# A change to a kernel

A Trainium2 kernel in raw Bass. Each change is traced through the code before it is run; then its result is given, and at the end why.

## The inputs

The reference program's inputs, by name, type and shape:

~~~text
x: float32 [16, 256, 256]
ctx_1024: float32 [16, 256, 256]
g_xattn: float32 [1]
g_ffn: float32 [1]
L0_xattn_W_kv: float32 [512, 256]
L0_xattn_b_kv: float32 [512]
L0_xattn_W_out: float32 [256, 256]
L0_xattn_b_out: float32 [256]
L0_ffn_gate_w: float32 [8, 256]
L0_ffn_w1: float32 [8, 256, 1024]
L0_ffn_w2: float32 [8, 1024, 256]
~~~

## The kernel

This version passes the check below. Parts that the changes do not touch are left out, as marked.

~~~python
from contextlib import ExitStack
import concourse.bass as bass
from concourse import mybir
def flamingo_gated_block_kernel(nc, x, ctx_in, g_xattn, g_ffn, W_kv, b_kv, W_out, b_out, gate_w, w1, w2, out):
    fp32 = mybir.dt.float32
    bf16 = mybir.dt.bfloat16
    f32r = mybir.dt.float32r
    u32 = mybir.dt.uint32
    ALU = mybir.AluOpType
    ACT = mybir.ActivationFunctionType
    AX = mybir.AxisListType
    B, T, D = x.shape
    E, _, F = w1.shape
    P = 128
    H = 16
    DK = D // H
    CAP = 2 * T // E
    G = 4
    BG = B // G
    J = T // P
    TG = BG * J
    DC = D // P
    FC = F // P
    PR = BG // 2
    EARLY, LATE, ROUTING = (11, 11), (12, 13), (4, 12)
    HV, HP = max(LATE), H - min(ROUTING)
    EPS = 1e-5
    Q = 4
    FQ = F // Q
    NT = G * TG
    NE = G * E
    LAG = 3
    XB = 6
    N0 = E + LAG
    R0 = BG * E
    R2 = J * R0
    n1 = NT - N0 + 1
    gl = G - 1
    routing = lambda s: s % TG == 2 and s > TG
    heads = lambda t: ROUTING if routing(t) else LATE if t >= N0 - 1 else EARLY
    assert 2 * CAP == P and TG == E and BG == 4 and n1 == NE - E - 2
    x_t = x.rearrange("b (j p) c -> (b j) p c", p=P)
    c_t = ctx_in.rearrange("b (j p) c -> (b j) p c", p=P)
# ... lines 44 to 47 left out
    w1x_d = nc.dram_tensor("w1_parts", [E * Q, P, 2, DC, FQ], fp32).ap()
    xn_d = [nc.dram_tensor(f"xn_scratch{g}", [TG * P, D], fp32).ap() for g in range(G)]
    es = ExitStack()
    with es:
        def sb(name, shape, dt=fp32):
            return es.enter_context(nc.sbuf_tensor(name, shape, dt))
        def sb_overlaid(first, second):
            with nc.sbuf_tensor(*first) as one:
                pass
            return one, sb(*second)
        def sem(name):
            return es.enter_context(nc.semaphore(name))
        def sems(name, k):
            return [sem(f"{name}{i}") for i in range(k)]
        ident = sb("ident", [P, P])
        minus_ident = sb("minus_ident", [P, P], f32r)
        ones_b = sb("ones_b", [3, P], bf16)
        neg_half = sb("neg_half", [P, 2])
# ... lines 66 to 72 left out
        xt = sb("xt", [P, XB, D])
# ... lines 74 to 86 left out
        S = sb("S", [P, H * DK])
        Sc = sb("Sc", [P, H * DK])
# ... lines 89 to 93 left out
        x2 = sb("x2", [P, 2, D])
        x_junk = sb("x_junk", [P, D])
        x_sum = sb("x_sum", [P, 1])
        x_mean = sb("x_mean", [P, 2])
        x_square = sb("x_square", [P, 1])
        x_shift = sb("x_shift", [P, 1])
        eps = sb("eps", [P, 1])
# ... lines 101 to 103 left out
        x2_mean = sb("x2_mean", [P, 2])
        x2_shift = sb("x2_shift", [P, 1])
        ve = sb("ve", [P, 2])
        rs = sb("rs", [P, 2])
        xn = sb("xn", [P, 2, D])
        xnT = sb("xnT", [P, DC, P])
        lg = sb("lg", [P, J, BG, E])
# ... lines 111 to 129 left out
        w1in, w1s = sb_overlaid(("w1in", [P, Q, 2, DC, FQ], fp32), ("w1s", [P, Q, 2, DC, FQ], f32r))
        w2l, w2s = sb_overlaid(("w2l", [P, 2, FC, D], f32r), ("w2s", [P, 2, FC, D], fp32))
        w1raw = sb("w1raw", [P, 2, Q, DC, FQ])
        w2h = sb("w2h", [P, FC, D], f32r)
        hp0 = sb("hp0", [P, FC, BG * CAP], f32r)
        hh = [hp0[:, :, :], hp1[:, 0:FC * BG * CAP].rearrange("p (f n) -> p f n", f=FC)]
        ys = sb("ys", [P, 2, PR, D])
        bank = [es.enter_context(nc.psum_tensor(f"bank{i}", [P, 512], fp32)) for i in range(8)]
        KV, S0, S1, HB, YB, XT = bank[0:2], bank[2], bank[3], bank[4:6], bank[6], bank[7]
        LB = HB + [YB, XT]
        rest_loaded = sem("rest_loaded")
        setup_loaded, setup_b, gates_loaded, gates_tanh = sem("setup_loaded"), sem("setup_b"), sem("gates_loaded"), sem("gates_tanh")
        ident_ready, consts_ready, base_ready = sem("ident_ready"), sem("consts_ready"), sem("base_ready")
        setup_t, setup_ev = sem("setup_t"), sem("setup_ev")
        bias_rows, bias_step, bias_moved = sem("bias_rows"), sem("bias_step"), sem("bias_moved")
        grec_ready, eps_ready, ve_set, shift_ready = sem("grec_ready"), sem("eps_ready"), sem("ve_set"), sem("shift_ready")
        shift2_ready = sem("shift2_ready")
        x_loaded, c_loaded = sems("x_loaded", XB), sems("c_loaded", 2)
        ctT_psum, ctT_ready, kv_psum, kvs_ready = sem("ctT_psum"), sem("ctT_ready"), sem("kv_psum"), sem("kvs_ready")
        x_step, vex_ready, x2_step, ve_ready, rs_ready = (
            sem("x_step"), sem("vex_ready"), sem("x2_step"), sem("ve_ready"), sem("rs_ready"))
        q_ready, xn_ready = sem("q_ready"), sem("xn_ready")
        prodv_s, prodp_s, tree_s = sem("prodv_s"), sem("prodp_s"), sem("tree_s")
        Sv_done, Sp_done, mx_done, Sc_ready, E_ready, den_done, rden_done = (
            sem("Sv_done"), sem("Sp_done"), sem("mx_done"), sem("Sc_ready"), sem("E_ready"), sem("den_done"), sem("rden_done"))
        cov_done, cop_done, con_ready = sem("cov_done"), sem("cop_done"), sem("con_ready")
        coT_psum, coT_ready, wo_psum, x2_ready = sem("coT_psum"), sem("coT_ready"), sem("wo_psum"), sem("x2_ready")
# ... lines 157 to 168 left out
        raw_loaded, high_made, low_psum, low_made, parts_stored = (
            [sems("raw_even", Q), sems("raw_odd", Q)], sem("high_made"), sem("low_psum"), sem("low_made"), sems("parts_stored", Q))
# ... lines 171 to 175 left out
        def _(sp):
            def load_x(t):
                if t >= XB:
                    sp.wait_ge(x2_ready, t - XB + 1)
                sp.dma_start(xt[:, t % XB, :], x_t[t]).then_inc(x_loaded[t % XB], 16)
            def load_c(t):
                if t >= 2:
                    sp.wait_ge(ctT_psum, t - 1)
                sp.dma_start(ct[:, t % 2, :], c_t[t]).then_inc(c_loaded[t % 2], 16)
            def store_x2(t):
                sp.wait_ge(x2_ready, t + 1)
                sp.dma_start(o_t[t], x2[:, t % 2, :]).then_inc(x2_stored[t % 2], 16)
            def store_xn(t):
                sp.wait_ge(xn_ready, t + 1)
                sp.dma_start(xn_d[t // TG][P * (t % TG):P * (t % TG) + P, :], xn[:, t % 2, :]).then_inc(xn_stored[t % 2], 16)
            def load_w1(n, k):
                if n > 0:
                    sp.wait_ge(h_psum, Q * (n - 1) + k + 1)
                sp.dma_start(w1in[:, k], w1x_d[Q * (n % E) + k]).then_inc(w1_loaded[k], 16)
            def load_raw(e, k):
                if e > 1:
                    sp.wait_ge(low_psum, Q * (e - 2) + k + 1)
                sp.dma_start(w1raw[:, e % 2, k], w1_q[e, k]).then_inc(raw_loaded[e % 2][k], 16)
            def store_parts(e, k):
                sp.wait_ge(low_made, Q * e + k + 1)
                sp.dma_start(w1x_d[Q * e + k], w1s[:, k].bitcast(fp32)).then_inc(parts_stored[k], 16)
            def load_w2(n):
                if n >= 2:
                    sp.wait_ge(y_psum, 2 * (n - 1))
                sp.dma_start(w2s[:, n % 2, :, :], w2_d[n % E]).then_inc(w2_loaded[n % 2], 16)
# ... lines 206 to 228 left out
            for s in range(NT):
                n = s - N0
                if s + 3 < NT:
                    load_c(s + 3)
                if s == N0 - 1:
                    for k in range(Q):
                        sp.wait_ge(parts_stored[k], 16 * E)
                        load_w1(0, k)
                if 0 <= n and n + 1 < NE:
                    for k in range(2):
                        load_w1(n + 1, k)
                if s + 4 < NT:
                    load_x(s + 4)
                if s < E:
                    for k in range(2):
                        store_parts(s, k)
                        if s + 2 < E:
                            load_raw(s + 2, k)
                if 2 <= s <= NT + 1:
                    store_xn(s - 2)
                if s < E:
                    for k in range(2, Q):
                        store_parts(s, k)
                        if s + 2 < E:
                            load_raw(s + 2, k)
                if 0 <= n and n + 1 < NE:
                    for k in range(2, Q):
                        load_w1(n + 1, k)
# ... lines 257 to 277 left out
        def _(pool):
            def share(heads, in0, in1, dst, n_tree, done, root=None):
                full = [P, heads, DK, DK]
                in0, in1 = in0.unsqueeze(1).broadcast_to(full), in1.unsqueeze(2).broadcast_to(full)
                pv = prod_p[:, 0:heads * DK * DK].rearrange("p (h a b) -> p h a b", a=DK, b=DK)
                pool.tensor_tensor(pv, in0, in1, ALU.mult).then_inc(prodp_s, 1)
                if root is not None:
                    rsqrt(root)
                pool.wait_ge(prodp_s, n_tree + 1)
                src = prod_p[:, 0:heads * DK * DK].rearrange("p (r b) -> p r b", b=DK)
                for k, buf in enumerate((tree_a, tree_b, tree_c)):
                    w = DK >> (k + 1)
                    nxt = buf[:, 0:heads * DK * w].rearrange("p (r b) -> p r b", b=w)
                    pool.tensor_tensor(nxt, src[:, :, 0:w], src[:, :, w:2 * w], ALU.add).then_inc(tree_s, 1)
                    pool.wait_ge(tree_s, 3 * n_tree + k + 1)
                    src = nxt
                pool.tensor_tensor(dst.rearrange("p (r b) -> p r b", b=1), src[:, :, 0:1], src[:, :, 1:2], ALU.add).then_inc(done, 1)
            def rsqrt(n):
                if n < NT:
                    pool.wait_ge(vex_ready, n + 1)
                if n >= 3:
                    pool.wait_ge(ve_ready, n - 2)
                if n >= 1:
                    pool.wait_ge(q_ready, min(n, NT))
                if n >= 4:
                    pool.wait_ge(xn_ready, n - 3)
                pool.tensor_tensor(rs[:, :], ve[:, :], neg_half[:, :], ALU.pow).then_inc(rs_ready, 1)
            def scores(t):
                hk = heads(t)[0]
                qi = q[:, t % 2, :].rearrange("p (h d) -> p h d", d=DK)[:, hk:H, :]
                Kv = kvs[:, t % 2, 0:D].rearrange("p (t d) -> p t d", d=DK)
                pool.wait_ge(q_ready, t + 1)
                pool.wait_ge(kvs_ready, t + 1)
                if t > 0:
                    pool.wait_ge(Sc_ready, t)
                share(H - hk, Kv, qi, S[:, hk * DK:H * DK], 2 * t, Sp_done, t + 1 if routing(t) else None)
            def values(t):
                hc = heads(t)[1]
                Vv = kvs[:, t % 2, D:2 * D].rearrange("p (d t) -> p d t", t=DK)
                Ev = Ex[:, :].rearrange("p (h t) -> p h t", t=DK)[:, hc:H, :]
                pool.wait_ge(E_ready, t + 1)
                if t > 0:
                    pool.wait_ge(con_ready, t)
                share(H - hc, Vv, Ev, co[:, hc * DK:H * DK], 2 * t + 1, cop_done)
            def gather(n):
                g, e = n // E, n % E
                if e == 0:
                    pool.wait_ge(ids_ready, 2 * (g + 1))
                    for stored in xn_stored:
                        pool.wait_ge(stored, 16 * (TG // 2) * (g + 1))
                if n >= 2:
                    pool.wait_ge(xt_psum, n - 1)
                for p in range(PR):
                    pool.indirect_dma_start(out=xg[:, n % 2, p, :], out_offset=None, in_=xn_d[g][:, :],
                                            in_offset=bass.IndirectOffsetOnAxis(ap=ids[:, g % 2, p * E + e:p * E + e + 1], axis=0)
                                            ).then_inc(xg_loaded[n % 2][p], 16)
            def add_rows(n):
                g, e = n // E, n % E
                if e == 0:
                    for stored in x2_stored:
                        pool.wait_ge(stored, 16 * (TG // 2) * (g + 1))
                for p in range(PR):
                    pool.wait_ge(y_ready, 2 * n + p + 1)
                    if n > 0:
                        pool.wait_ge(added[p], 16 * n)
                    pool.indirect_dma_start(out=out_rows[:, :],
                                            out_offset=bass.IndirectOffsetOnAxis(ap=ids[:, g % 2, p * E + e:p * E + e + 1], axis=0),
                                            in_=ys[:, n % 2, p, :], in_offset=None, element_offset=g * TG * P * D,
                                            compute_op=ALU.add).then_inc(added[p], 16)
            def rows_in(s):
                m = s - E - 1
                if m >= 0 and m % E != 0 and m < NE:
                    gather(m)
            def first_rows_in(s):
                m = s - E - 2
                if m >= 0 and m % E == 0 and m < NE:
                    gather(m)
            def rows_out(s):
                if 0 <= s - N0 - 2 < NE:
                    add_rows(s - N0 - 2)
# ... lines 358 to 374 left out
            for s in range(NT):
                scores(s)
                if not routing(s):
                    rsqrt(s + 1)
                rows_out(s)
                first_rows_in(s)
                if not routing(s):
                    rows_in(s)
                values(s)
                if routing(s):
                    rows_in(s)
            rsqrt(NT + 1)
            gather(n1 + 1)
            rsqrt(NT + 2)
            add_rows(n1 - 3)
            add_rows(n1 - 2)
            gather(n1 + 2)
# ... lines 392 to 400 left out
        def _(dve):
            def wait_apart(sem, value):
                dve.wait_ge(sem, value)
                dve.memset(spare[:, :], 0.0)
            def products(heads, in0, in1, dst, n, done):
                full = [P, heads, DK, DK]
                in0, in1 = in0.unsqueeze(1).broadcast_to(full), in1.unsqueeze(2).broadcast_to(full)
                pv = prod_v[:, 0:heads * DK * DK].rearrange("p (h a b) -> p h a b", a=DK, b=DK)
                dve.tensor_tensor(pv, in0, in1, ALU.mult).then_inc(prodv_s, 1)
                dve.wait_ge(prodv_s, n + 1)
                dve.tensor_reduce(dst, prod_v[:, 0:heads * DK * DK].rearrange("p (r b) -> p r b", b=DK), axis=AX.X, op=ALU.add).then_inc(done, 1)
            def residual(t):
                dve.wait_ge(wo_psum, t + 1)
                if t >= 2:
                    dve.wait_ge(x2_stored[t % 2], 16 * (t // 2))
                dve.scalar_tensor_tensor(x2[:, t % 2, :], S0[:, 0:D], tanh_g[:, 0:1], xt[:, t % XB, :],
                                         ALU.mult, ALU.add).then_inc(x2_ready, 1)
            def tile(t):
                hk, hc = heads(t)
                kvp = KV[t % 2]
                row_max, row_rec = kvp[:, 0:H], kvp[:, H:2 * H]
                Kp = kvp[:, 0:D].rearrange("p (t d) -> p t d", d=DK)
                Vp = kvp[:, D:2 * D].rearrange("p (d t) -> p d t", t=DK)
                qi = q[:, t % 2, :].rearrange("p (h d) -> p h d", d=DK)[:, 0:hk, :]
                Ev = Ex[:, :].rearrange("p (h t) -> p h t", t=DK)
                dve.wait_ge(kvs_ready, t + 1)
                dve.wait_ge(q_ready, t + 1)
                products(hk, Kp, qi, S[:, 0:hk * DK], 2 * t, Sv_done)
                if routing(t):
                    choose_tokens(t // TG - 1)
                dve.wait_ge(Sp_done, t + 1)
                dve.wait_ge(Sv_done, t + 1)
                Sv = S[:, :].rearrange("p (h t) -> p h t", t=DK)
                dve.reduce_max(row_max, Sv, AX.X).then_inc(mx_done, 1)
                dve.wait_ge(mx_done, t + 1)
                if t > 0:
                    dve.wait_ge(E_ready, t)
                dve.tensor_tensor(Sc[:, :].rearrange("p (h t) -> p h t", t=DK), Sv,
                                  row_max.unsqueeze(2).broadcast_to([P, H, DK]), ALU.subtract).then_inc(Sc_ready, 1)
                if t > 0:
                    residual(t - 1)
                if routing(t):
# ... lines 443 to 462 left out
            def gate_start(g):
                dve.wait_ge(lg_ready, TG * (g + 1))
                dve.reduce_max(gmx, v8(lg), AX.X).then_inc(gstep, 1)
                dve.wait_ge(gstep, 3 * g + 1)
                dve.tensor_tensor(v8(lgs), v8(lg), bc(gmx), ALU.subtract).then_inc(gstep, 1)
# ... lines 468 to 474 left out
            def take_probs(g):
                dve.wait_ge(prT_psum, g + 1)
                dve.tensor_copy(work[:, :], XT[0:R2, 0:P]).then_inc(work_ready, 1)
                wait_apart(work_ready, g + 1)
                if g > 0:
                    dve.wait_ge(route_psum, g)
# ... lines 481 to 509 left out
            def choose_tokens(g):
                take_probs(g)
                top_rounds(g, range(CAP // 8))
                lists_out(g)
# ... lines 514 to 527 left out
            def low_tokens(n):
                dve.wait_ge(xh_ready, n + 1)
                dve.tensor_tensor(xin[:, n % 2, 1].rearrange("p c n -> p (c n)"), XT[:, :],
                                  xin[:, n % 2, 0].rearrange("p c n -> p (c n)").bitcast(fp32), ALU.subtract).then_inc(xin_ready, 1)
# ... lines 532 to 587 left out
        def _(act):
            def copy(dst, src, done):
                act.activation(dst, src, ACT.Copy).then_inc(done, 1)
            def take_ctT(t):
                act.wait_ge(ctT_psum, t + 1)
                copy(ctT[:, :, :].rearrange("p c t -> p (c t)"), S0[:, 0:D], ctT_ready)
            def take_kv(t):
                act.wait_ge(kv_psum, t + 1)
                if t >= 2:
                    act.wait_ge(cop_done, t - 1)
                copy(kvs[:, t % 2, :], KV[t % 2][:, :], kvs_ready)
            def exponentials(t):
                act.wait_ge(Sc_ready, t + 1)
                if t > 0:
                    act.wait_ge(cov_done, t)
                    act.wait_ge(cop_done, t)
                act.activation(Ex[:, :], Sc[:, :], ACT.Exp, scale=DK ** -0.5).then_inc(E_ready, 1)
            def take_coT(t):
                act.wait_ge(coT_psum, t + 1)
                copy(coT[:, :, :].rearrange("p c t -> p (c t)"), S1[:, 0:D], coT_ready)
            def x_stats(t):
                act.wait_ge(x_loaded[t % XB], 16 * (t // XB) + 16)
                act.activation(x_junk[:, :], xt[:, t % XB, :], ACT.Copy, accum_out=x_sum[:, :]).then_inc(x_step, 1)
                act.wait_ge(x_step, 3 * t + 1)
                act.activation(x_mean[:, t % 2:t % 2 + 1], x_sum[:, :], ACT.Copy, scale=-1.0 / D).then_inc(x_step, 1)
                act.wait_ge(x_step, 3 * t + 2)
                act.activation(x_junk[:, :], xt[:, t % XB, :], ACT.Square, bias=x_mean[:, t % 2:t % 2 + 1],
                               accum_out=x_square[:, :]).then_inc(x_step, 1)
                act.wait_ge(x_step, 3 * t + 3)
                if t > 0:
                    act.wait_ge(rs_ready, t)
                act.activation(ve[:, 0:1], x_square[:, :], ACT.Identity, bias=eps[:, :], scale=1.0 / D).then_inc(vex_ready, 1)
            def x2_stats(t):
                act.wait_ge(x2_ready, t + 1)
                act.activation(x_junk[:, :], x2[:, t % 2, :], ACT.Copy, accum_out=x2_sum[:, :]).then_inc(x2_step, 1)
                act.wait_ge(x2_step, 3 * t + 1)
                act.activation(x2_mean[:, t % 2:t % 2 + 1], x2_sum[:, :], ACT.Copy, scale=-1.0 / D).then_inc(x2_step, 1)
                act.wait_ge(x2_step, 3 * t + 2)
                act.activation(x_junk[:, :], x2[:, t % 2, :], ACT.Square, bias=x2_mean[:, t % 2:t % 2 + 1],
                               accum_out=x2_square[:, :]).then_inc(x2_step, 1)
                act.wait_ge(x2_step, 3 * t + 3)
                act.wait_ge(rs_ready, t + 3)
                act.activation(ve[:, 1:2], x2_square[:, :], ACT.Identity, bias=eps[:, :], scale=1.0 / D).then_inc(ve_ready, 1)
            def make_q(t):
                act.wait_ge(rs_ready, t + 1)
                act.activation(x_shift[:, :], x_mean[:, t % 2:t % 2 + 1], ACT.Copy, scale=rs[:, 0:1]).then_inc(shift_ready, 1)
                act.wait_ge(shift_ready, t + 1)
                if t >= 2:
                    act.wait_ge(Sv_done, t - 1)
                    act.wait_ge(Sp_done, t - 1)
                act.activation(q[:, t % 2, :], xt[:, t % XB, :], ACT.Identity, bias=x_shift[:, :], scale=rs[:, 0:1]).then_inc(q_ready, 1)
            def make_xn(t):
                act.wait_ge(rs_ready, t + 4)
                act.activation(x2_shift[:, :], x2_mean[:, t % 2:t % 2 + 1], ACT.Copy, scale=rs[:, 1:2]).then_inc(shift2_ready, 1)
                act.wait_ge(shift2_ready, t + 1)
                if t >= 2:
                    act.wait_ge(xnT_psum, t - 1)
                    act.wait_ge(xn_stored[t % 2], 16 * (t // 2))
                act.activation(xn[:, t % 2, :], x2[:, t % 2, :], ACT.Identity, bias=x2_shift[:, :], scale=rs[:, 1:2]).then_inc(xn_ready, 1)
            def take_xnT(t):
                act.wait_ge(xnT_psum, t + 1)
                copy(xnT[:, :, :].rearrange("p c t -> p (c t)"), S1[:, 0:D], xnT_ready)
            def take_logits(t):
                act.wait_ge(lg_psum, t + 1)
                i = t % TG
                copy(lg[:, i % J, i // J, :], S1[:, D:D + E], lg_ready)
            def gate_exp(g):
                act.wait_ge(gstep, 3 * g + 2)
                act.activation(pe_[:, :, :, :].rearrange("p j b e -> p (j b e)"),
                               lgs[:, :, :, :].rearrange("p j b e -> p (j b e)"), ACT.Exp).then_inc(gexp_ready, 1)
            def take_xh(n):
                act.wait_ge(xt_psum, n + 1)
                copy(xin[:, n % 2, 0].rearrange("p c n -> p (c n)"), XT[:, :], xh_ready)
            def gelu(n, k):
                act.wait_ge(h_psum, Q * n + k + 1)
                act.activation(hT[:, n % 2, 2 * k:2 * k + 2, :].rearrange("p f n -> p (f n)"), HB[k % 2][:, :], ACT.Gelu).then_inc(h_ready, 1)
# ... lines 664 to 673 left out
            def make_high(e, k):
                act.wait_ge(raw_loaded[e % 2][k], 16 * (e // 2 + 1))
                if e > 0:
                    act.wait_ge(parts_stored[k], 16 * e)
                copy(w1s[:, k, 0], w1raw[:, e % 2, k], high_made)
            def take_low(e, k):
                act.wait_ge(low_psum, Q * e + k + 1)
                copy(w1s[:, k, 1], LB[k][:, :].rearrange("p (c f) -> p c f", c=DC), low_made)
            for a in range(DC):
                rows = W_kv[2 * P * a:2 * P * (a + 1), :].rearrange("(n two) c -> two n c", two=2)
                for kv in range(2):
# ... lines 685 to 703 left out
            make_q(0)
            take_ctT(1)
            x_stats(1)
            for s in range(N0 - 1):
                if s > 0:
                    take_coT(s - 1)
                take_kv(s + 1)
                if s < E:
                    make_high(s, 0)
                    make_high(s, 1)
                exponentials(s)
                if s < E:
                    take_low(s, 0)
                    take_low(s, 1)
                make_q(s + 1)
                if s >= 2:
                    make_xn(s - 2)
                if s < E:
                    make_high(s, 2)
                    make_high(s, 3)
                x_stats(s + 2)
                if s >= 2:
                    take_xnT(s - 2)
                if s < E:
                    take_low(s, 2)
                    take_low(s, 3)
                if s >= 2:
                    take_logits(s - 2)
                if routing(s + 1):
                    gate_exp(s // TG - 1)
                take_ctT(s + 2)
                if s >= 1:
                    x2_stats(s - 1)
            for s in range(N0 - 1, NT):
                n = s - N0
                if routing(s):
# ... lines 740 to 743 left out
                    take_coT(s - 1)
                    take_kv(s + 1)
                    make_xn(s - 2)
                    x_stats(s + 2)
                    make_q(s + 1)
                    act.activation(exp_warm[:, :], tanh_g[:, 0:1], ACT.Exp)
                    take_xnT(s - 2)
# ... lines 751 to 768 left out
                exponentials(s)
                take_xh(n + 1)
                make_xn(s - 2)
                if s + 2 < NT:
                    x_stats(s + 2)
                if routing(s + 1):
                    make_q(s + 1)
                take_xnT(s - 2)
# ... lines 777 to 825 left out
        def _(pe):
            def transposes(dst, src, n):
                for c in range(n):
                    ins = pe.transpose(dst[:, P * c:P * (c + 1)], src[:, P * c:P * (c + 1)], ident[:, :])
                return ins
            def ctx_transposes(t):
                pe.wait_ge(c_loaded[t % 2], 16 * (t // 2) + 16)
                if 2 <= t <= N0:
                    pe.wait_ge(ctT_ready, t)
                    pe.wait_ge(x2_ready, t - 2)
                elif t > N0:
                    pe.wait_ge(x2_ready, t - 2)
                transposes(S0, ct[:, t % 2, :], DC).then_inc(ctT_psum, 1)
            def project_kv(t):
                pe.wait_ge(ctT_ready, t + 1)
                if t >= 2:
                    pe.wait_ge(cov_done, t - 1)
                for c in range(DC):
                    pe.matmul(KV[t % 2][:, :], ctT[:, c, :], wkvT[:, c, :], start=(c == 0), stop=False)
                if t == 0:
                    pe.wait_ge(bias_step, 5)
                    for k in range(3):
                        ins = pe.matmul(KV[0][:, :], ones_b[0:1, :], bias_pc[0:1, k, 0:2 * D], start=False, stop=(k == 2))
                    ins.then_inc(kv_psum, 1)
                    return
                if t == 1:
                    pe.wait_ge(bias_moved, 3 * 16)
                pe.matmul(KV[t % 2][:, :], ones_b[:, :], bias_b[:, 0:2 * D], start=False, stop=True).then_inc(kv_psum, 1)
            def co_transposes(t):
                pe.wait_ge(con_ready, t + 1)
                if t >= 2:
                    pe.wait_ge(lg_ready, t - 1)
                transposes(S1, con[:, :], DC).then_inc(coT_psum, 1)
            def project_out(t):
                pe.wait_ge(coT_ready, t + 1)
                for c in range(DC):
                    pe.matmul(S0[:, 0:D], coT[:, c, :], woT[:, c, :], start=(c == 0), stop=False)
                pe.matmul(S0[:, 0:D], ones_b[:, :], bias_b[:, 2 * D:3 * D], start=False, stop=True).then_inc(wo_psum, 1)
            def xn_transposes(t):
                pe.wait_ge(xn_ready, t + 1)
                if t == NT - 1:
                    pe.wait_ge(lg_ready, t)
                transposes(S1, xn[:, t % 2, :], DC).then_inc(xnT_psum, 1)
            def logits(t):
                pe.wait_ge(xnT_ready, t + 1)
                for c in range(DC):
                    ins = pe.matmul(S1[:, D:D + E], xnT[:, c, :], gwT[:, c, :], start=(c == 0), stop=(c == DC - 1))
                ins.then_inc(lg_psum, 1)
            def prob_transposes(g):
                pe.wait_ge(pr_ready, g + 1)
                pe.wait_ge(xin_ready, E * g if g < gl else n1 + 1)
                pe.transpose(XT[0:R2, 0:P], pr[:, :, :, :].rearrange("p j b e -> p (j b e)"), ident[:, :]).then_inc(prT_psum, 1)
            def route_columns(g):
                pe.wait_ge(lists_ready, 2 * (g + 1))
                pe.wait_ge(xin_ready, E * g)
                for v in range(2):
                    ins = pe.matmul(XT[:, T + R0 * v:T + R0 * (v + 1)], lists2[:, v].rearrange("r b s -> r (b s)"),
                                    ident[0:R0, 0:R0], start=True, stop=True)
                ins.then_inc(route_psum, 1)
# ... lines 885 to 896 left out
            def hidden(n, k):
                pe.wait_ge(w1_loaded[k], 16 * (n + 1))
                if k == 0:
                    pe.wait_ge(xin_ready, n + 1)
                if 4 * n + k >= 2:
                    pe.wait_ge(h_ready, 4 * n + k - 1)
                terms = [(c, w, x_) for c in range(DC) for w, x_ in ((0, 0), (0, 1), (1, 0))]
                for f in range(2):
                    for m, (c, w, x_) in enumerate(terms):
                        ins = pe.matmul(HB[k % 2][:, D * f:D * (f + 1)], w1in[:, k, w, c, P * f:P * (f + 1)].bitcast(f32r),
                                        xin[:, n % 2, x_, c, :], start=(m == 0), stop=(m == len(terms) - 1))
                ins.then_inc(h_psum, 1)
            def outputs(n, p):
# ... lines 910 to 921 left out
                for f in range(FC):
# ... lines 923 to 929 left out
                    ins = pe.matmul(dst, hl[:, n % 2, f, cols], w2h[:, f, :], start=False, stop=(f == FC - 1))
                ins.then_inc(y_psum, 1)
            def low_part(e, k):
                pe.wait_ge(high_made, Q * e + k + 1)
                if e > 0:
                    pe.wait_ge(low_made, Q * (e - 1) + k + 1)
                pe.matmul(LB[k][:, :], ident[:, :], w1raw[:, e % 2, k].rearrange("p c f -> p (c f)"), start=True, stop=False)
                pe.matmul(LB[k][:, :], minus_ident[:, :], w1s[:, k, 0].rearrange("p c f -> p (c f)"),
                          start=False, stop=True).then_inc(low_psum, 1)
            pe.wait_ge(ident_ready, 2)
            ctx_transposes(0)
            pe.wait_ge(setup_loaded, 4 * 16)
            for c in range(DC):
# ... lines 943 to 954 left out
            pe.wait_ge(setup_ev, 2 * DC)
            pe.wait_ge(minus_ready, 1)
            for s in range(N0 - 1):
                if s > 0:
                    co_transposes(s - 1)
                project_kv(s + 1)
                if s > 0:
                    project_out(s - 1)
                if s < E:
                    for k in range(2):
                        low_part(s, k)
                if s >= 2:
                    xn_transposes(s - 2)
                if s < E:
                    for k in range(2, Q):
                        low_part(s, k)
                if s >= 2:
                    logits(s - 2)
                ctx_transposes(s + 2)
            pe.wait_ge(low_made, Q * E)
            for s in range(N0 - 1, NT):
                n = s - N0
                if n >= 0 and s + 1 < NT:
                    ctx_transposes(s + 1)
                if routing(s):
                    prob_transposes(s // TG - 1)
                if n >= 0:
                    hidden(n, 0)
                    hidden(n, 1)
                co_transposes(s - 1)
# ... lines 985 to 1044 left out
_INS = ['x', 'ctx_1024', 'g_xattn', 'g_ffn', 'L0_xattn_W_kv', 'L0_xattn_b_kv', 'L0_xattn_W_out', 'L0_xattn_b_out',
        'L0_ffn_gate_w', 'L0_ffn_w1', 'L0_ffn_w2']
_OUTS = [((16, 256, 256), 'float32')]
def kernel(**inputs):
# ... lines 1049 to 1054 left out
    for name in _INS:
        a = _np.ascontiguousarray(inputs[name])
        arrays[f"in_{name}_dram"] = a
        args.append(nc.dram_tensor(f"in_{name}_dram", a.shape, _mybir.dt.from_np(a.dtype), kind="ExternalInput").ap())
    for i, (shape, dtype) in enumerate(_OUTS):
        dt = _mybir.dt.from_np(_np.dtype(dtype))
        args.append(nc.dram_tensor(f"out_{i}_dram", shape, dt, kind="ExternalOutput").ap())
# ... lines 1062 to 1066 left out
~~~

## The check

Each version is built for the chip and then run in the instruction-level simulator with its race detector on. The run must end, and the outputs must be finite and agree with the reference within bounds. A version can fail by a data race, a semaphore race, a deadlock, NaN or inf, wrong values, a read of memory that it has not written, or a refusal by the build. The simulator fills memory that was never written with NaN and refuses most reads of bytes that still belong to an earlier tile. The race detector takes semaphore waits and drains, with what follows from them, as order. Queue order serves between TensorE's matmuls and transposes, except in the row-tile case below; on another engine it does not order a compute instruction's write after an earlier compute instruction's read, whatever the distance. It also counts as data races, when nothing orders them, two engines on one PSUM bank and 32-partition quadrant, reads included; two matmuls from different row tiles of one tiling mode into one bank and quadrant; and two Pool instructions in which different Q7 cores both read or both write the same 16 partitions, the cores being counted from each operand's start partition. A wait on an engine's compute instruction covers its earlier compute instructions. Most reads of SBUF or PSUM bytes last written under another tensor's name are refused, padding included.

## Change 1, to the kernel above

~~~diff
--- before.py
+++ after.py
@@ -22,7 +22,8 @@
     DC = D // P
     FC = F // P
     PR = BG // 2
-    EARLY, LATE, ROUTING = (11, 11), (12, 13), (4, 12)
+    START, EARLY, LATE, FIRST_ROUTING, ROUTING = (11, 11), (12, 11), (12, 13), (9, 8), (4, 12)
+    HR = 8
     HV, HP = max(LATE), H - min(ROUTING)
     EPS = 1e-5
     Q = 4
@@ -37,7 +38,11 @@
     n1 = NT - N0 + 1
     gl = G - 1
     routing = lambda s: s % TG == 2 and s > TG
-    heads = lambda t: ROUTING if routing(t) else LATE if t >= N0 - 1 else EARLY
+    summed = lambda t: 0 < t < N0
+    heads = lambda t: (START if t == 0 else FIRST_ROUTING if t == N0 - 1 else EARLY if t < N0 - 1 else
+                       ROUTING if routing(t) else LATE)
+    Sc_count = lambda t: t + 1 + min(t, N0 - 1)
+    quarters = lambda s: [divmod(i, Q) for i in range(3 * s, min(3 * s + 3, Q * E))]
     assert 2 * CAP == P and TG == E and BG == 4 and n1 == NE - E - 2
     x_t = x.rearrange("b (j p) c -> (b j) p c", p=P)
     c_t = ctx_in.rearrange("b (j p) c -> (b j) p c", p=P)
@@ -94,7 +99,8 @@
         x2 = sb("x2", [P, 2, D])
         x_junk = sb("x_junk", [P, D])
         x_sum = sb("x_sum", [P, 1])
-        x_mean = sb("x_mean", [P, 2])
+        sum_max = sb("sum_max", [P, HR])
+        x_mean = sb("x_mean", [P, 4])
         x_square = sb("x_square", [P, 1])
         x_shift = sb("x_shift", [P, 1])
         eps = sb("eps", [P, 1])
@@ -104,7 +110,7 @@
         x2_mean = sb("x2_mean", [P, 2])
         x2_shift = sb("x2_shift", [P, 1])
         ve = sb("ve", [P, 2])
-        rs = sb("rs", [P, 2])
+        rs = sb("rs", [P, 2, 2])
         xn = sb("xn", [P, 2, D])
         xnT = sb("xnT", [P, DC, P])
         lg = sb("lg", [P, J, BG, E])
@@ -131,12 +137,13 @@
         w2l, w2s = sb_overlaid(("w2l", [P, 2, FC, D], f32r), ("w2s", [P, 2, FC, D], fp32))
         w1raw = sb("w1raw", [P, 2, Q, DC, FQ])
         w2h = sb("w2h", [P, FC, D], f32r)
-        hp0 = sb("hp0", [P, FC, BG * CAP], f32r)
+        hp0, prod_s = sb_overlaid(("hp0", [P, FC, BG * CAP], f32r), ("prod_s", [P, DK * HR * DK], fp32))
         hh = [hp0[:, :, :], hp1[:, 0:FC * BG * CAP].rearrange("p (f n) -> p f n", f=FC)]
         ys = sb("ys", [P, 2, PR, D])
         bank = [es.enter_context(nc.psum_tensor(f"bank{i}", [P, 512], fp32)) for i in range(8)]
         KV, S0, S1, HB, YB, XT = bank[0:2], bank[2], bank[3], bank[4:6], bank[6], bank[7]
-        LB = HB + [YB, XT]
+        LB = HB + [XT]
+        SP = YB[:, 0:HR * DK]
         rest_loaded = sem("rest_loaded")
         setup_loaded, setup_b, gates_loaded, gates_tanh = sem("setup_loaded"), sem("setup_b"), sem("gates_loaded"), sem("gates_tanh")
         ident_ready, consts_ready, base_ready = sem("ident_ready"), sem("consts_ready"), sem("base_ready")
@@ -150,6 +157,7 @@
             sem("x_step"), sem("vex_ready"), sem("x2_step"), sem("ve_ready"), sem("rs_ready"))
         q_ready, xn_ready = sem("q_ready"), sem("xn_ready")
         prodv_s, prodp_s, tree_s = sem("prodv_s"), sem("prodp_s"), sem("tree_s")
+        prods_ready, sums_psum = sem("prods_ready"), sem("sums_psum")
         Sv_done, Sp_done, mx_done, Sc_ready, E_ready, den_done, rden_done = (
             sem("Sv_done"), sem("Sp_done"), sem("mx_done"), sem("Sc_ready"), sem("E_ready"), sem("den_done"), sem("rden_done"))
         cov_done, cop_done, con_ready = sem("cov_done"), sem("cop_done"), sem("con_ready")
@@ -191,6 +199,8 @@
             def load_w1(n, k):
                 if n > 0:
                     sp.wait_ge(h_psum, Q * (n - 1) + k + 1)
+                if n < E:
+                    sp.wait_ge(parts_stored[k], 16 * (n + 1))
                 sp.dma_start(w1in[:, k], w1x_d[Q * (n % E) + k]).then_inc(w1_loaded[k], 16)
             def load_raw(e, k):
                 if e > 1:
@@ -232,25 +242,22 @@
                     load_c(s + 3)
                 if s == N0 - 1:
                     for k in range(Q):
-                        sp.wait_ge(parts_stored[k], 16 * E)
                         load_w1(0, k)
                 if 0 <= n and n + 1 < NE:
                     for k in range(2):
                         load_w1(n + 1, k)
                 if s + 4 < NT:
                     load_x(s + 4)
-                if s < E:
-                    for k in range(2):
-                        store_parts(s, k)
-                        if s + 2 < E:
-                            load_raw(s + 2, k)
+                for e, k in quarters(s)[0:1]:
+                    store_parts(e, k)
+                    if e + 2 < E:
+                        load_raw(e + 2, k)
                 if 2 <= s <= NT + 1:
                     store_xn(s - 2)
-                if s < E:
-                    for k in range(2, Q):
-                        store_parts(s, k)
-                        if s + 2 < E:
-                            load_raw(s + 2, k)
+                for e, k in quarters(s)[1:3]:
+                    store_parts(e, k)
+                    if e + 2 < E:
+                        load_raw(e + 2, k)
                 if 0 <= n and n + 1 < NE:
                     for k in range(2, Q):
                         load_w1(n + 1, k)
@@ -295,13 +302,13 @@
             def rsqrt(n):
                 if n < NT:
                     pool.wait_ge(vex_ready, n + 1)
-                if n >= 3:
-                    pool.wait_ge(ve_ready, n - 2)
-                if n >= 1:
-                    pool.wait_ge(q_ready, min(n, NT))
                 if n >= 4:
-                    pool.wait_ge(xn_ready, n - 3)
-                pool.tensor_tensor(rs[:, :], ve[:, :], neg_half[:, :], ALU.pow).then_inc(rs_ready, 1)
+                    pool.wait_ge(ve_ready, n - 3)
+                if n >= 2:
+                    pool.wait_ge(q_ready, min(n - 1, NT))
+                if n >= 6:
+                    pool.wait_ge(xn_ready, n - 5)
+                pool.tensor_tensor(rs[:, n % 2, :], ve[:, :], neg_half[:, :], ALU.pow).then_inc(rs_ready, 1)
             def scores(t):
                 hk = heads(t)[0]
                 qi = q[:, t % 2, :].rearrange("p (h d) -> p h d", d=DK)[:, hk:H, :]
@@ -309,8 +316,8 @@
                 pool.wait_ge(q_ready, t + 1)
                 pool.wait_ge(kvs_ready, t + 1)
                 if t > 0:
-                    pool.wait_ge(Sc_ready, t)
-                share(H - hk, Kv, qi, S[:, hk * DK:H * DK], 2 * t, Sp_done, t + 1 if routing(t) else None)
+                    pool.wait_ge(Sc_ready, Sc_count(t - 1))
+                share(H - hk, Kv, qi, S[:, hk * DK:H * DK], 2 * t, Sp_done, 1 if t == 0 else t + 2 if routing(t) else None)
             def values(t):
                 hc = heads(t)[1]
                 Vv = kvs[:, t % 2, D:2 * D].rearrange("p (d t) -> p d t", t=DK)
@@ -375,7 +382,7 @@
             for s in range(NT):
                 scores(s)
                 if not routing(s):
-                    rsqrt(s + 1)
+                    rsqrt(s + 2)
                 rows_out(s)
                 first_rows_in(s)
                 if not routing(s):
@@ -383,9 +390,9 @@
                 values(s)
                 if routing(s):
                     rows_in(s)
-            rsqrt(NT + 1)
+            rsqrt(NT + 2)
             gather(n1 + 1)
-            rsqrt(NT + 2)
+            rsqrt(NT + 3)
             add_rows(n1 - 3)
             add_rows(n1 - 2)
             gather(n1 + 2)
@@ -409,6 +416,17 @@
                 dve.tensor_tensor(pv, in0, in1, ALU.mult).then_inc(prodv_s, 1)
                 dve.wait_ge(prodv_s, n + 1)
                 dve.tensor_reduce(dst, prod_v[:, 0:heads * DK * DK].rearrange("p (r b) -> p r b", b=DK), axis=AX.X, op=ALU.add).then_inc(done, 1)
+            def summed_products(t, half):
+                h0, h1 = HR // 2 * half, HR // 2 * (half + 1)
+                full = [P, DK, HR // 2, DK]
+                Kp = KV[t % 2][:, 0:D].rearrange("p (t d) -> p d t", d=DK).unsqueeze(2).broadcast_to(full)
+                qi = q[:, t % 2, :].rearrange("p (h d) -> p d h", d=DK)[:, :, h0:h1].unsqueeze(3).broadcast_to(full)
+                pv = prod_s[:, :].rearrange("p (d h t) -> p d h t", d=DK, t=DK)[:, :, h0:h1, :]
+                dve.wait_ge(kvs_ready, t + 1)
+                dve.wait_ge(q_ready, t + 1)
+                if t > 1:
+                    dve.wait_ge(sums_psum, t - 1)
+                dve.tensor_tensor(pv, Kp, qi, ALU.mult).then_inc(prods_ready, 1)
             def residual(t):
                 dve.wait_ge(wo_psum, t + 1)
                 if t >= 2:
@@ -421,22 +439,35 @@
                 row_max, row_rec = kvp[:, 0:H], kvp[:, H:2 * H]
                 Kp = kvp[:, 0:D].rearrange("p (t d) -> p t d", d=DK)
                 Vp = kvp[:, D:2 * D].rearrange("p (d t) -> p d t", t=DK)
-                qi = q[:, t % 2, :].rearrange("p (h d) -> p h d", d=DK)[:, 0:hk, :]
+                h0 = HR if summed(t) else 0
+                qi = q[:, t % 2, :].rearrange("p (h d) -> p h d", d=DK)[:, h0:hk, :]
                 Ev = Ex[:, :].rearrange("p (h t) -> p h t", t=DK)
                 dve.wait_ge(kvs_ready, t + 1)
                 dve.wait_ge(q_ready, t + 1)
-                products(hk, Kp, qi, S[:, 0:hk * DK], 2 * t, Sv_done)
+                products(hk - h0, Kp, qi, S[:, h0 * DK:hk * DK], 2 * t, Sv_done)
+                if summed(t + 1):
+                    summed_products(t + 1, 0)
                 if routing(t):
                     choose_tokens(t // TG - 1)
+                if t > 0:
+                    dve.wait_ge(E_ready, t)
+                Sv = S[:, :].rearrange("p (h t) -> p h t", t=DK)
+                Sd = Sc[:, :].rearrange("p (h t) -> p h t", t=DK)
+                if summed(t):
+                    dve.wait_ge(sums_psum, t)
+                    Sm = SP.rearrange("p (h t) -> p h t", t=DK)
+                    dve.reduce_max(sum_max[:, :], Sm, AX.X).then_inc(mx_done, 1)
+                    dve.wait_ge(mx_done, Sc_count(t) - 1)
+                    dve.tensor_tensor(Sd[:, 0:HR], Sm, sum_max[:, :].unsqueeze(2).broadcast_to([P, HR, DK]),
+                                      ALU.subtract).then_inc(Sc_ready, 1)
                 dve.wait_ge(Sp_done, t + 1)
                 dve.wait_ge(Sv_done, t + 1)
-                Sv = S[:, :].rearrange("p (h t) -> p h t", t=DK)
-                dve.reduce_max(row_max, Sv, AX.X).then_inc(mx_done, 1)
-                dve.wait_ge(mx_done, t + 1)
-                if t > 0:
-                    dve.wait_ge(E_ready, t)
-                dve.tensor_tensor(Sc[:, :].rearrange("p (h t) -> p h t", t=DK), Sv,
-                                  row_max.unsqueeze(2).broadcast_to([P, H, DK]), ALU.subtract).then_inc(Sc_ready, 1)
+                dve.reduce_max(row_max[:, h0:H], Sv[:, h0:H], AX.X).then_inc(mx_done, 1)
+                dve.wait_ge(mx_done, Sc_count(t))
+                dve.tensor_tensor(Sd[:, h0:H], Sv[:, h0:H], row_max[:, h0:H].unsqueeze(2).broadcast_to([P, H - h0, DK]),
+                                  ALU.subtract).then_inc(Sc_ready, 1)
+                if summed(t + 1):
+                    summed_products(t + 1, 1)
                 if t > 0:
                     residual(t - 1)
                 if routing(t):
@@ -597,7 +628,7 @@
                     act.wait_ge(cop_done, t - 1)
                 copy(kvs[:, t % 2, :], KV[t % 2][:, :], kvs_ready)
             def exponentials(t):
-                act.wait_ge(Sc_ready, t + 1)
+                act.wait_ge(Sc_ready, Sc_count(t))
                 if t > 0:
                     act.wait_ge(cov_done, t)
                     act.wait_ge(cop_done, t)
@@ -609,9 +640,9 @@
                 act.wait_ge(x_loaded[t % XB], 16 * (t // XB) + 16)
                 act.activation(x_junk[:, :], xt[:, t % XB, :], ACT.Copy, accum_out=x_sum[:, :]).then_inc(x_step, 1)
                 act.wait_ge(x_step, 3 * t + 1)
-                act.activation(x_mean[:, t % 2:t % 2 + 1], x_sum[:, :], ACT.Copy, scale=-1.0 / D).then_inc(x_step, 1)
+                act.activation(x_mean[:, t % 4:t % 4 + 1], x_sum[:, :], ACT.Copy, scale=-1.0 / D).then_inc(x_step, 1)
                 act.wait_ge(x_step, 3 * t + 2)
-                act.activation(x_junk[:, :], xt[:, t % XB, :], ACT.Square, bias=x_mean[:, t % 2:t % 2 + 1],
+                act.activation(x_junk[:, :], xt[:, t % XB, :], ACT.Square, bias=x_mean[:, t % 4:t % 4 + 1],
                                accum_out=x_square[:, :]).then_inc(x_step, 1)
                 act.wait_ge(x_step, 3 * t + 3)
                 if t > 0:
@@ -626,24 +657,24 @@
                 act.activation(x_junk[:, :], x2[:, t % 2, :], ACT.Square, bias=x2_mean[:, t % 2:t % 2 + 1],
                                accum_out=x2_square[:, :]).then_inc(x2_step, 1)
                 act.wait_ge(x2_step, 3 * t + 3)
-                act.wait_ge(rs_ready, t + 3)
+                act.wait_ge(rs_ready, t + 4)
                 act.activation(ve[:, 1:2], x2_square[:, :], ACT.Identity, bias=eps[:, :], scale=1.0 / D).then_inc(ve_ready, 1)
             def make_q(t):
                 act.wait_ge(rs_ready, t + 1)
-                act.activation(x_shift[:, :], x_mean[:, t % 2:t % 2 + 1], ACT.Copy, scale=rs[:, 0:1]).then_inc(shift_ready, 1)
+                act.activation(x_shift[:, :], x_mean[:, t % 4:t % 4 + 1], ACT.Copy, scale=rs[:, t % 2, 0:1]).then_inc(shift_ready, 1)
                 act.wait_ge(shift_ready, t + 1)
                 if t >= 2:
                     act.wait_ge(Sv_done, t - 1)
                     act.wait_ge(Sp_done, t - 1)
-                act.activation(q[:, t % 2, :], xt[:, t % XB, :], ACT.Identity, bias=x_shift[:, :], scale=rs[:, 0:1]).then_inc(q_ready, 1)
+                act.activation(q[:, t % 2, :], xt[:, t % XB, :], ACT.Identity, bias=x_shift[:, :], scale=rs[:, t % 2, 0:1]).then_inc(q_ready, 1)
             def make_xn(t):
-                act.wait_ge(rs_ready, t + 4)
-                act.activation(x2_shift[:, :], x2_mean[:, t % 2:t % 2 + 1], ACT.Copy, scale=rs[:, 1:2]).then_inc(shift2_ready, 1)
+                act.wait_ge(rs_ready, t + 5)
+                act.activation(x2_shift[:, :], x2_mean[:, t % 2:t % 2 + 1], ACT.Copy, scale=rs[:, t % 2, 1:2]).then_inc(shift2_ready, 1)
                 act.wait_ge(shift2_ready, t + 1)
                 if t >= 2:
                     act.wait_ge(xnT_psum, t - 1)
                     act.wait_ge(xn_stored[t % 2], 16 * (t // 2))
-                act.activation(xn[:, t % 2, :], x2[:, t % 2, :], ACT.Identity, bias=x2_shift[:, :], scale=rs[:, 1:2]).then_inc(xn_ready, 1)
+                act.activation(xn[:, t % 2, :], x2[:, t % 2, :], ACT.Identity, bias=x2_shift[:, :], scale=rs[:, t % 2, 1:2]).then_inc(xn_ready, 1)
             def take_xnT(t):
                 act.wait_ge(xnT_psum, t + 1)
                 copy(xnT[:, :, :].rearrange("p c t -> p (c t)"), S1[:, 0:D], xnT_ready)
@@ -678,7 +709,7 @@
                 copy(w1s[:, k, 0], w1raw[:, e % 2, k], high_made)
             def take_low(e, k):
                 act.wait_ge(low_psum, Q * e + k + 1)
-                copy(w1s[:, k, 1], LB[k][:, :].rearrange("p (c f) -> p c f", c=DC), low_made)
+                copy(w1s[:, k, 1], LB[(Q * e + k) % 3][:, :].rearrange("p (c f) -> p c f", c=DC), low_made)
             for a in range(DC):
                 rows = W_kv[2 * P * a:2 * P * (a + 1), :].rearrange("(n two) c -> two n c", two=2)
                 for kv in range(2):
@@ -704,36 +735,34 @@
             make_q(0)
             take_ctT(1)
             x_stats(1)
+            x_stats(2)
+            make_q(1)
             for s in range(N0 - 1):
+                parts = quarters(s)
+                take_kv(s + 1)
                 if s > 0:
                     take_coT(s - 1)
-                take_kv(s + 1)
-                if s < E:
-                    make_high(s, 0)
-                    make_high(s, 1)
+                make_high(*parts[0])
+                make_high(*parts[1])
+                take_low(*parts[0])
                 exponentials(s)
-                if s < E:
-                    take_low(s, 0)
-                    take_low(s, 1)
-                make_q(s + 1)
+                if s + 2 < N0:
+                    make_q(s + 2)
                 if s >= 2:
                     make_xn(s - 2)
-                if s < E:
-                    make_high(s, 2)
-                    make_high(s, 3)
-                x_stats(s + 2)
+                take_low(*parts[1])
+                make_high(*parts[2])
+                if s >= 1:
+                    x2_stats(s - 1)
+                x_stats(s + 3)
                 if s >= 2:
                     take_xnT(s - 2)
-                if s < E:
-                    take_low(s, 2)
-                    take_low(s, 3)
+                take_low(*parts[2])
                 if s >= 2:
                     take_logits(s - 2)
                 if routing(s + 1):
                     gate_exp(s // TG - 1)
                 take_ctT(s + 2)
-                if s >= 1:
-                    x2_stats(s - 1)
             for s in range(N0 - 1, NT):
                 n = s - N0
                 if routing(s):
@@ -744,7 +773,11 @@
                     take_coT(s - 1)
                     take_kv(s + 1)
                     make_xn(s - 2)
-                    x_stats(s + 2)
+                    x_stats(s + 3)
+                    for e, k in quarters(s):
+                        make_high(e, k)
+                    for e, k in quarters(s):
+                        take_low(e, k)
                     make_q(s + 1)
                     act.activation(exp_warm[:, :], tanh_g[:, 0:1], ACT.Exp)
                     take_xnT(s - 2)
@@ -769,8 +802,8 @@
                 exponentials(s)
                 take_xh(n + 1)
                 make_xn(s - 2)
-                if s + 2 < NT:
-                    x_stats(s + 2)
+                if s + 3 < NT:
+                    x_stats(s + 3)
                 if routing(s + 1):
                     make_q(s + 1)
                 take_xnT(s - 2)
@@ -874,6 +907,8 @@
             def prob_transposes(g):
                 pe.wait_ge(pr_ready, g + 1)
                 pe.wait_ge(xin_ready, E * g if g < gl else n1 + 1)
+                if g == 0:
+                    pe.wait_ge(low_made, Q * E - 2)
                 pe.transpose(XT[0:R2, 0:P], pr[:, :, :, :].rearrange("p j b e -> p (j b e)"), ident[:, :]).then_inc(prT_psum, 1)
             def route_columns(g):
                 pe.wait_ge(lists_ready, 2 * (g + 1))
@@ -931,11 +966,19 @@
                 ins.then_inc(y_psum, 1)
             def low_part(e, k):
                 pe.wait_ge(high_made, Q * e + k + 1)
-                if e > 0:
-                    pe.wait_ge(low_made, Q * (e - 1) + k + 1)
-                pe.matmul(LB[k][:, :], ident[:, :], w1raw[:, e % 2, k].rearrange("p c f -> p (c f)"), start=True, stop=False)
-                pe.matmul(LB[k][:, :], minus_ident[:, :], w1s[:, k, 0].rearrange("p c f -> p (c f)"),
+                i = Q * e + k
+                if i >= 3:
+                    pe.wait_ge(low_made, i - 2)
+                pe.matmul(LB[i % 3][:, :], ident[:, :], w1raw[:, e % 2, k].rearrange("p c f -> p (c f)"), start=True, stop=False)
+                pe.matmul(LB[i % 3][:, :], minus_ident[:, :], w1s[:, k, 0].rearrange("p c f -> p (c f)"),
                           start=False, stop=True).then_inc(low_psum, 1)
+            def score_sums(t):
+                pe.wait_ge(prods_ready, 2 * t)
+                if t > 1:
+                    pe.wait_ge(Sc_ready, Sc_count(t - 1))
+                for d in range(DK):
+                    ins = pe.matmul(SP, ident[:, :], prod_s[:, HR * DK * d:HR * DK * (d + 1)], start=(d == 0), stop=(d == DK - 1))
+                ins.then_inc(sums_psum, 1)
             pe.wait_ge(ident_ready, 2)
             ctx_transposes(0)
             pe.wait_ge(setup_loaded, 4 * 16)
@@ -955,29 +998,31 @@
             pe.wait_ge(setup_ev, 2 * DC)
             pe.wait_ge(minus_ready, 1)
             for s in range(N0 - 1):
+                parts = quarters(s)
                 if s > 0:
                     co_transposes(s - 1)
                 project_kv(s + 1)
+                low_part(*parts[0])
                 if s > 0:
                     project_out(s - 1)
-                if s < E:
-                    for k in range(2):
-                        low_part(s, k)
+                low_part(*parts[1])
                 if s >= 2:
                     xn_transposes(s - 2)
-                if s < E:
-                    for k in range(2, Q):
-                        low_part(s, k)
+                score_sums(s + 1)
+                low_part(*parts[2])
                 if s >= 2:
                     logits(s - 2)
                 ctx_transposes(s + 2)
-            pe.wait_ge(low_made, Q * E)
             for s in range(N0 - 1, NT):
                 n = s - N0
                 if n >= 0 and s + 1 < NT:
                     ctx_transposes(s + 1)
                 if routing(s):
                     prob_transposes(s // TG - 1)
+                for e, k in quarters(s):
+                    low_part(e, k)
+                if n == 0:
+                    pe.wait_ge(low_made, Q * E)
                 if n >= 0:
                     hidden(n, 0)
                     hidden(n, 1)
~~~

### Trace

1. Hunks in order:
   - Head-split constants become `START`, `EARLY`, `FIRST_ROUTING` and so on. `summed`, `Sc_count` and `quarters` are added.
   - `sum_max` is new, `x_mean` widens to 4 columns, and `rs` gains a slot dimension.
   - `prod_s` overlays `hp0`.
   - `LB` shrinks to three banks (4, 5, 7), and `SP` is a view of bank 6.
   - Semaphores `prods_ready` and `sums_psum` are added.
   - SP: `load_w1` gets `parts_stored[k] >= 16 * (n + 1)`, the `16 * E` wait goes, and the stores follow `quarters`.
   - Pool: `rsqrt` runs one tile further ahead.
   - DVE: `summed_products` is added, and the max/subtract is split in two.
   - ACT: counts and order of `make_q`, `x_stats`, `make_high` and `take_low` change.
   - PE: `low_part` uses `i % 3`, `score_sums` is added, and the `low_made` waits move.

2. Sizes. T = D = 256 and CAP = 64, so E = TG = 8, J = 2, NT = 32, N0 = 11, DK = 16. `LB[k][:, :]` viewed as `(c f)` with 512 columns and DC = 2 gives FQ = 256 and FC = 8. `prod_s` has 16·8·16 = 2048 floats and `hp0` has 8·256 = 2048, so the overlay adds no space. The other growth is a few dozen bytes.

3. Head counts. START gives DVE 11 and Pool 5. EARLY gives DVE heads 8..11, Pool 12..15, and the summed path 0..7. Tile 10 gives DVE head 8 and Pool 9..15. Pool's largest share stays within HP = 12 and DVE's within HV = 13. Every head is covered once.

4. `Sc_count`: t = 0 gives 1, t = 1 gives 3, t = 10 gives 21, t = 11 gives 22. Tiles 1..10 increment `Sc_ready` twice, tiles 0 and 11 onward once. The counts match. `mx_done` follows the same sequence, and the summed half waits for `Sc_count(t) - 1`.

5. `score_sums(1)` at PE s = 0 waits for `prods_ready` 2. Both halves come from `tile(0)`, which needs `kvs_ready` 2 (`take_kv(1)` first in ACT's s = 0) and `q_ready` 2 (`make_q(1)` before the loop). `make_q(1)` needs `rs_ready` 2, which Pool gives inside `scores(0)` through root 1. That in turn needs tile 0's q and kv, which precede. No cycle appears. The next write of `prod_s` waits for `sums_psum`, and the next write of `SP` waits for `Sc_ready`, so bank 6 alternates in order. Moving and stationary operands are both fp32 in SBUF, and the output is 128 columns in one bank.

6. `rs` slots. `rsqrt(n)` overwrites slot n % 2, last read by `make_q(n-2)` (`q_ready` n - 1) and `make_xn(n-6)` (`xn_ready` n - 5). `make_xn(t)` reads the second column of slot t % 2 after `rs_ready` t + 5, the result of `rsqrt(t+4)`, whose parity is the same. `rsqrt(t+4)` waits for `ve_ready` t + 1, so x2's variance is in. At t = 8 it is `rsqrt(12)`, issued inside `scores(10)` with root 12. That closes.

7. Does the three-bank rotation hold? `low_part` i waits for `low_made` i - 2, meaning quarter i - 3 has been evacuated, and that used the same bank. At s = 10, i = 30 uses bank 4 and i = 31 uses bank 5. `prob_transposes(0)` writes XT (bank 7), last used by i = 29, after `low_made` 30 = `Q * E - 2`. `hidden(0, 0)` comes after `low_made` 32. These are ordered.

8. Quarter schedule. `quarters(9)` = i 27, 28, 29 = (6,3), (7,0), (7,1). `quarters(10)` = i 30, 31 = (7,2), (7,3). So at s = N0 - 1 = 10 two quarters have not yet been made or stored.

9. The SP program at s = 10 first runs
   `for k in range(Q): load_w1(0, k)`,
   and only later in the same trip `store_parts(7, 2)` and `store_parts(7, 3)`. `load_w1(0, k)` has n = 0, so no `h_psum` wait applies, and it waits only for `parts_stored[k] >= 16`. That is one completed store, the one for e = 0, reached long before.

10. Which bytes does that load write? `w1in, w1s = sb_overlaid(("w1in", [P, Q, 2, DC, FQ], fp32), ("w1s", [P, Q, 2, DC, FQ], f32r))`. `sb_overlaid` enters the first tensor, leaves it, and allocates the second in the freed space. Shapes and element sizes are equal, so `w1in[:, k]` and `w1s[:, k]` are the same bytes. Protection of the DRAM source `w1x_d[k]` (expert 0's part) is enough for the read side. The question is whether anything protects the SBUF destination. The removed line `sp.wait_ge(parts_stored[k], 16 * E)` did both jobs.

11. Test k = 2. Remaining users of `w1s[:, 2]` are the store of (6,2), `make_high(7, 2)`, `low_part(7, 2)`, `take_low(7, 2)` and the store of (7,2). ACT runs `make_high(7, 2)` in its s = 10 trip after waiting for `raw_loaded` and `parts_stored[2] >= 16 * 7`. It has no wait on `w1_loaded`. SP does not wait for anything of (7,2) before the load; the highest earlier count is `low_made` 30 from `store_parts(7, 1)`, which covers quarters through (7,1). So the load's DMA write and ACT's write of `w1s[:, 2, 0]` are unordered in both directions. The store of (7,2), issued later by SP, also reads those bytes while the load may still be writing. The Trainium skill's DMA page says two DMAs on one queue are not ordered and that only the completion semaphore gives order, so the SP queue does not close this.

12. Test k = 0. `store_parts(7, 0)` is issued at s = 9 and reads `w1s[:, 0]`. `load_w1(0, 0)` then overwrites the same bytes after `parts_stored[0] >= 16`, where 128 would be that store's completion. k = 1 is the same.

13. Could a left-out line order it? The SP loop around s = 10 is printed down to its last `load_w1(n + 1, k)`, and `load_w1` is printed whole. Lines 206 to 228 precede the loop, before quarter (7,0) exists. `make_high`, `take_low` and ACT's trip near them are printed too, and the left-out lines 740 to 743 on ACT could not make SP wait before its load.

14. Does a hang come first? At s = 10 the load does not block, the stores of (7,2) and (7,3) wait for `low_made` 31 and 32, and ACT and PE produce them. Later `load_w1(n)` for n ≥ 1 is issued after those stores. No cycle is seen. `prod_s` under `hp0`: the printed `score_sums(10)` is before `hidden(0, 0)` on PE, so gelu-dependent writes of `hp0` follow it; the exact writers are left out.

15. Weighing. The SBUF overlap of `w1in` and `w1s` at s = 10 is unordered on every schedule, for expert 7's last two quarters. Its later effects would be corrupted weight parts or a read of bytes under the other name, but the unordered accesses are met first. The forecast is a data race.

Verdict before the run: it fails with a data race (chance of passing: 4 in 100).

### Result

The version deadlocked.

~~~text
DeadlockException: Deadlock detected!
simulate(): machine quiescent with 6 timeline(s) still parked — deadlock:
  Core 0: PE waits for ACT, ACT waits for PE.
  Core 0: PE is stuck at I-6513 (EventSemaphore, just before kernel.py:972): high_made (Sem205) is 30 and must be >= 31. ACT I-4480 (Activation, kernel.py:621) would add 1, but comes 12 instructions after I-4459, where ACT is stuck; 1 more instruction would add to it.
  Core 0: ACT is stuck at I-4459 (Activation, kernel.py:621): coT_psum (Sem152) is 9 and must be >= 10. PE I-6523 (Matmult, kernel.py:862) would add 1, but comes 8 instructions after I-6513, where PE is stuck; 22 more instructions would add to it.
  Core 0: DVE is stuck at I-2748 (EventSemaphore, just before kernel.py:434): wo_psum (Sem154) is 9 and must be >= 10. PE I-6532 (Matmult, kernel.py:896) would add 1, but comes 15 instructions after I-6513, where PE is stuck; 22 more instructions would add to it.
  Core 0: PL is stuck at I-1098 (EventSemaphore, just before kernel.py:338): ids_ready (Sem173) is 0 and must be >= 2. DVE I-2751 (TensorTensor, kernel.py:553) would add 1, but comes 2 instructions after I-2748, where DVE is stuck; 7 more instructions would add to it.
  Core 0: SP is stuck at I-275 (DMACopy, kernel.py:211): low_made (Sem207) is 30 and must be >= 31. ACT I-4485 (Activation, kernel.py:621) would add 1, but comes 15 instructions after I-4459, where ACT is stuck; 1 more instruction would add to it.
~~~

## Trying a fix

PE lacks `high_made` 31, quarter (7,2), in `low_part(7, 2)` at s = 10. ACT would add it in `make_high`, but is stuck earlier in that trip: `take_coT(9)` needs `coT_psum` 10, from `co_transposes(9)`, which PE runs after `low_part`. The added `quarters(s)` loops set this off; step 14 missed it. DVE (`wo_psum`), Pool (`ids_ready`) and SP (`low_made`) follow. Moving PE's loops just below `co_transposes` would likely fail too: `take_kv(11)` also precedes `make_high` and needs a left-out projection. ACT must therefore make and take the quarters before `take_coT(9)`. Steps 9 to 11 found a second fault: for k = 2 and 3 `load_w1(0, k)` overwrites `w1s` early. It needs 16 * E stores, and must come after SP issues (7,2) and (7,3).

~~~diff
--- before.py
+++ after.py
@@ -200,6 +200,6 @@
                 if n > 0:
                     sp.wait_ge(h_psum, Q * (n - 1) + k + 1)
-                if n < E:
-                    sp.wait_ge(parts_stored[k], 16 * (n + 1))
+                if n == 0:
+                    sp.wait_ge(parts_stored[k], 16 * E)
                 sp.dma_start(w1in[:, k], w1x_d[Q * (n % E) + k]).then_inc(w1_loaded[k], 16)
             def load_raw(e, k):
@@ -241,7 +241,4 @@
                 if s + 3 < NT:
                     load_c(s + 3)
-                if s == N0 - 1:
-                    for k in range(Q):
-                        load_w1(0, k)
                 if 0 <= n and n + 1 < NE:
                     for k in range(2):
@@ -259,4 +256,7 @@
                     if e + 2 < E:
                         load_raw(e + 2, k)
+                if s == N0 - 1:
+                    for k in range(Q):
+                        load_w1(0, k)
                 if 0 <= n and n + 1 < NE:
                     for k in range(2, Q):
@@ -771,12 +771,12 @@
                         gelu(n, 0)
                         gelu(n, 1)
+                    for e, k in quarters(s):
+                        make_high(e, k)
+                    for e, k in quarters(s):
+                        take_low(e, k)
                     take_coT(s - 1)
                     take_kv(s + 1)
                     make_xn(s - 2)
                     x_stats(s + 3)
-                    for e, k in quarters(s):
-                        make_high(e, k)
-                    for e, k in quarters(s):
-                        take_low(e, k)
                     make_q(s + 1)
                     act.activation(exp_warm[:, :], tanh_g[:, 0:1], ACT.Exp)
~~~

ACT now feeds `high_made` 31 and 32 before it needs `coT_psum` 10. Its wait for `low_psum` only needs PE past `prob_transposes(0)`, which `take_coT(9)` needed as well. SP issues the last stores, then waits for 128 on each `parts_stored[k]`, so the overlaid bytes are free. Counts and space stay unchanged. The risk is a fault in later trips, in left-out users of `hp0`, bank 6 or `rs`, that the deadlock hid; a pass is somewhat likelier than not. Chance of passing: 70 in 100.

The patched version passed the check.

The run confirms that the cycle is gone and that the two mends hold together; neither was tested alone, and the patched version was not run on a chip. The cause's "It needs 16 * E stores" is false: `16 * E` is the count 128, eight stores of 16. Two of its "must" claims are too strict. By the cycle shown, PE's loops could instead go below everything that ACT waits for ahead of `make_high`, though that rests on left-out lines and was not run. Only `load_w1(0, 2)` and `load_w1(0, 3)` must follow the stores of (7,2) and (7,3); with the wait for `16 * E`, the loads for k = 0 and 1 could stay ahead of them, since SP issues (7,0) and (7,1) in the trip before. Given up is an overlap: `load_w1(0, 0)` and `load_w1(0, 1)` now also follow SP's stores of (7,2) and (7,3). The `quarters` schedule stays.

## Why change 1 failed

The deciding rule comes from the code and the message: each engine takes its waits in program order, so two waits that each stand before the other's increment cannot be met.

Before the change, the trips with s < E made and took all 32 quarters, so no routing trip fed `low_part`. SP's wait for `16 * E` kept the loads off the bytes of `w1s`.

A chip would hang too: the Trainium skill's page on PSUM gives ScalarE a strict FIFO, and TensorE's matmuls start in program order.

The trace in hindsight. Step 14 is the false one: "the stores of (7,2) and (7,3) wait for `low_made` 31 and 32, and ACT and PE produce them. … No cycle is seen." It assumed that the producers run and never set the two engines' order at s = 10 side by side. Step 7's ordering holds in the code, but the `low_made` 32 that it names was not reached in the failing run.

Step 15's ranking fell with it. The overlap of steps 9 to 11 stands in the failing version's code. SP was parked at a `store_parts` after those loads, so they were issued, yet the message names no race; what the detector would say of them without the hang was not run. The patched version lacks this fault: `load_w1(0, k)` waits for `16 * E` and follows SP's last stores.

To carry over. When a change adds producer and consumer calls to a later loop trip on two engines, list both engines' calls of that trip in order and check that no wait ahead of the call that feeds the other engine's earlier wait needs an increment that stands behind that earlier wait.
